# A change to a kernel

A Trainium2 kernel in Tile. Each change is traced through the code before it is run; then its result is given, and at the end why.

## The inputs

The reference program's inputs, by name, type and shape:

~~~text
x: float32 [4, 512, 256]
ctx_1024: float32 [4, 1601, 256]
L0_xattn_gamma_media: float32 [256]
L0_xattn_beta_media: float32 [256]
L0_xattn_gamma_lat: float32 [256]
L0_xattn_beta_lat: float32 [256]
L0_xattn_Wq: float32 [256, 1024]
L0_xattn_bq: float32 [1024]
L0_xattn_Wkv: float32 [256, 2048]
L0_xattn_bkv: float32 [2048]
L0_xattn_Wo: float32 [1024, 256]
L0_xattn_bo: float32 [256]
L0_ffn_w_router: float32 [256, 8]
L0_ffn_w1: float32 [8, 256, 1024]
L0_ffn_w2: float32 [8, 1024, 256]
L0_ffn_bias: float32 [1, 1, 256]
L1_xattn_Wq: float32 [256, 256]
L1_xattn_Wk: float32 [256, 256]
L1_xattn_Wv: float32 [256, 256]
L1_ffn_W1: float32 [8, 256, 1024]
L1_ffn_b1: float32 [8, 1024]
L1_ffn_W2: float32 [8, 1024, 256]
L1_ffn_b2: float32 [8, 256]
L1_ffn_Wr: float32 [256, 8]
L1_ffn_br: float32 [8]
~~~

## The kernel

This version passes the check below. Parts that the changes do not touch are left out, as marked.

~~~python
# ... lines 1 to 4 stand in the diff
from concourse._compat import with_exitstack
from concourse.masks import make_identity
F32 = mybir.dt.float32
I32 = mybir.dt.int32
AF = mybir.ActivationFunctionType
ALU = mybir.AluOpType
AX = mybir.AxisListType
PSUM = bass.MemoryType.PSUM
DRAM = bass.MemoryType.DRAM
P = 128
B, S, D = 4, 512, 256
M = 1601
NT = S // P
NX = B * NT
DC = D // P
# ... lines 20 to 22 left out
L = S + M
NJ = -(-L // P)
NM = -(-M // P)
TAIL = M - (NM - 1) * P
NB = -(-L // P)
# ... lines 28 to 30 left out
HG = P // DH1
E, FF = 8, 1024
FC = FF // P
CAP = 2 * B * S // E
SLOTS = E * CAP
CT = CAP // P
NOWHERE = 65536.0
T = B * S
G = 256
GR = G // P
# ... lines 41 to 47 stand in the diff
WIDE = WB2 + FC
def rows_of(i, n, tail):
    return tail if i == n - 1 else P
# ... lines 51 to 56 stand in the diff
    make_identity(nc, ident)
    flip = [0]
    def evacuate(dst, src):
# ... lines 60 to 64 left out
    def ln_moments(pool, src, n, tail=P, mv=None, some=None):
        if mv is None:
            mv = pool.tile([P, n, 2], F32, tag=f"mv{n}", name="mv")
            if tail < P:
                nc.vector.memset(mv, 1.0)
        for i in some or range(n):
            r = rows_of(i, n, tail)
            st = pool.tile([P, 6], F32, tag="bnst", name="st")
            nc.vector.bn_stats(st[:r], src[:r, i, :])
            nc.vector.bn_aggr(mv[:r, i, :], st[:r])
# ... lines 75 to 85 stand in the diff
        nc.vector.tensor_tensor(t, t, ve, ALU.mult)
        nc.vector.tensor_scalar(t, t, -0.5, 1.5, ALU.mult, ALU.add)
        nc.vector.tensor_tensor(rs, rs, t, ALU.mult)
        return mv, rs
    def ln_apply(dst, src, mv, rs, i, r=P):
        nc.vector.tensor_scalar(
            dst[:r, i, :], src[:r, i, :], mv[:r, i, 0:1], rs[:r, i : i + 1], ALU.subtract, ALU.mult
        )
    def layernorm(pool, dst, src, n):
        mv, rs = ln_stats(pool, src, n)
        for i in range(n):
            ln_apply(dst, src, mv, rs, i)
    def transposed(psum, tag, dst, src, n):
        for c in range(DC):
            tp = psum.tile([P, 4, P], F32, tag=tag, name="tp")
            for i in range(n):
                nc.tensor.transpose(tp[:, i, :], src[:, i, c * P : (c + 1) * P], ident)
            evacuate(dst[:, c, :], tp.rearrange("p i q -> p (i q)")[:, : n * P])
    x = [const.tile([P, NT, D], F32, name=f"x{b}") for b in range(B)]
# ... lines 105 to 107 left out
    slot_x = dram.tile([SLOTS, D], F32, name="slot_x")
    slot_y = dram.tile([SLOTS, D], F32, name="slot_y")
# ... lines 110 to 126 left out
    before = const.tile([P, P], F32, name="before")
# ... lines 128 to 139 left out
    slot = [const.tile([P, NX], I32, name=f"slot{k}") for k in range(2)]
    wr = const.tile([P, DC, E], F32, name="wr")
    bias = const.tile([P, D], F32, name="bias")
    def route(b, rt, psum, tag):
        xn = rt.tile([P, NT, D], F32, tag="xn", name="xn")
# ... lines 145 to 149 left out
        def spread(t):
            return t.unsqueeze(2).to_broadcast([P, NT, E])
# ... lines 152 to 155 left out
        def choose():
# ... lines 157 to 202 left out
            for k in range(2):
                off, at, mine = small("off"), small("at"), wide("mine")
                nc.vector.tensor_tensor(mine, hot[k], ps, ALU.mult)
                nc.vector.tensor_reduce(off, mine, AX.X, ALU.add)
                nc.vector.scalar_tensor_tensor(at, chosen[k], float(CAP), off, ALU.mult, ALU.add)
                nc.vector.tensor_scalar(off, off, float(CAP), NOWHERE, ALU.is_ge, ALU.mult)
                nc.vector.tensor_tensor(at, at, off, ALU.add)
                nc.vector.tensor_copy(slot[k][:, mine_b], at)
        def send():
            for t in range(NT):
                for k in range(2):
                    j = b * NT + t
                    nc.gpsimd.indirect_dma_start(
                        out=slot_x[:, :],
                        out_offset=bass.IndirectOffsetOnAxis(ap=slot[k][:, j : j + 1], axis=0),
                        in_=xn[:, t, :],
                        in_offset=None,
                        bounds_check=SLOTS - 1,
                        oob_is_err=False,
                    )
# ... lines 223 to 245 stand in the diff
                nc.vector.scalar_tensor_tensor(
                    xs, got[2 * t + k], prob[k][:, j : j + 1], xs, ALU.mult, ALU.add
                )
# ... lines 249 to 252 left out
    number_i = const.tile([P, NG], I32, name="number_i")
    nc.gpsimd.iota(number_i, pattern=[[1, NG]], base=0, channel_multiplier=0)
    number = const.tile([P, NG], F32, name="number")
    nc.vector.tensor_copy(number, number_i)
    full = const.tile([P, T // G], F32, name="full")
    nc.vector.tensor_scalar(full, number[:, : T // G], float(G), None, ALU.mult)
# ... lines 259 to 271 left out
    b2 = const.tile([E, D], F32, name="b2")
    def load_second():
        nc.sync.dma_start(wr2, a["Wr"].rearrange("(c p) e -> p c e", p=P))
        nc.sync.dma_start(rbias, a["br"].partition_broadcast(P))
        nc.sync.dma_start(b2, a["b2"])
    def clear_rows(empty):
        nc.gpsimd.memset(empty, 0.0)
        nc.gpsimd.memset(empty[:, :, D : D + 1], NOWHERE)
        for rows in (rows_a, rows_b):
            n = rows.shape[0]
            for i in range(0, n, 4 * P):
                some = rows[i : min(i + 4 * P, n), :]
                nc.sync.dma_start(
                    some.rearrange("(p r) d -> p r d", p=P), empty[:, : some.shape[0] // P, :]
                )
# ... lines 287 to 293 stand in the diff
                xb[:, t, :],
                mv[:, t, 0:1],
                rs[:, t : t + 1],
# ... lines 297 to 299 left out
            nc.vector.tensor_scalar(
                pay[:, t, D : D + 1], lane, float((b * NT + first + t) * P), None, ALU.add
            )
        xnT = two.tile([P, DC, n * P], F32, tag="xnT2", name="xnT2")
        yield
        transposed(psum, tag, xnT, pay, n)
        yield
        ps = psum.tile([P, n, E], F32, tag=tag, name="ps_l2")
# ... lines 308 to 316 left out
        def wide(name):
            return two.tile([P, n, E], F32, tag=name, name=name)
        def small(name):
# ... lines 320 to 326 stand in the diff
        nc.vector.tensor_tensor(lg, ps, rbias.unsqueeze(1).to_broadcast([P, n, E]), ALU.add)
        for t in range(n):
            nc.vector.max(top[:, t, :], lg[:, t, :])
# ... lines 330 to 341 stand in the diff
            cand, hk, ck = wide("cand2"), wide(f"hot2{k}"), small(f"ch2{k}")
            nc.vector.scalar_tensor_tensor(cand, rest, -64.0, iota[:, :n], ALU.mult, ALU.add)
            nc.vector.tensor_reduce(ck, cand, AX.X, ALU.min)
            nc.vector.tensor_tensor(hk, cand, spread(ck), ALU.is_equal)
            nc.vector.tensor_scalar(ck, ck, 64.0, None, ALU.add)
            nc.vector.tensor_tensor(rest, rest, hk, ALU.subtract)
            hot.append(hk)
            chosen.append(ck)
# ... lines 350 to 356 stand in the diff
            nc.vector.tensor_copy(earlier[:, t, :], taken2)
            nc.vector.tensor_tensor(taken2, taken2, cnt[:, t, :], ALU.add)
        ps = psum.tile([P, n, E], F32, tag=tag, name="ps_c2")
        flat = "p t e -> p (t e)"
        nc.tensor.matmul(
            ps.rearrange(flat), lhsT=before, rhs=cnt.rearrange(flat), start=True, stop=False
        )
# ... lines 364 to 370 stand in the diff
            off, place, at, out_of = small("off2"), wide("place"), small("at2"), small("out_of")
            nc.vector.tensor_tensor(place, hot[k], ps, ALU.mult)
            nc.vector.tensor_reduce(off, place, AX.X, ALU.add)
            if b < B - 1:
                for to, width, past in (
                    (place_a, G, ALU.is_ge),
                    (place_b, PLACES, ALU.is_lt),
                ):
                    nc.vector.tensor_scalar(out_of, off, float(G), NOWHERE, past, ALU.mult)
                    nc.vector.tensor_tensor(out_of, out_of, off, ALU.add)
                    nc.vector.scalar_tensor_tensor(
                        at, chosen[k], float(width), out_of, ALU.mult, ALU.add
                    )
                    nc.vector.tensor_copy(to[k][:, mine_b], at)
            else:
                nc.vector.scalar_tensor_tensor(
                    at, chosen[k], float(PLACES), off, ALU.mult, ALU.add
                )
# ... lines 389 to 394 stand in the diff
                    j = b * NT + first + t
                    nc.gpsimd.indirect_dma_start(
                        out=rows[:, :],
                        out_offset=bass.IndirectOffsetOnAxis(ap=at[k][:, j : j + 1], axis=0),
                        in_=pay[:, t, :],
                        in_offset=None,
# ... lines 401 to 425 stand in the diff
        rt = st.enter_context(tc.tile_pool(name="a_rt", bufs=1))
        two = st.enter_context(tc.tile_pool(name="a_two", bufs=2))
        ps_s = st.enter_context(tc.tile_pool(name="a_ps_s", bufs=1, space=PSUM))
        ps_t = st.enter_context(tc.tile_pool(name="a_ps_t", bufs=2, space=PSUM))
        ps_o = st.enter_context(tc.tile_pool(name="a_ps_o", bufs=1, space=PSUM))
# ... lines 431 to 438 left out
        ):
            for k, name in enumerate(names):
                nc.sync.dma_start(dst[:, k, :], a[name])
        nc.sync.dma_start(bo, a["bo"].partition_broadcast(P))
        kvin = one.tile([P, DC, NB, 4, 32], F32, name="kvin")
        nc.vector.memset(kvin[:, :, NB - 2 :, 3, :], 0.0)
        attns = [one.tile([P, LP], F32, name=f"attn{i}") for i in range(2)]
# ... lines 446 to 466 left out
        def keys_input(b, ctx_b):
            state = {}
# ... lines 469 to 472 left out
            def latents():
                state["lat"] = lat = one.tile([P, NT, D], F32, tag="lat", name="lat")
# ... lines 475 to 482 left out
            def group(src, n0, n, col, gb, tail, total):
                for c in range(DC):
                    tp = ps_t.tile([P, 4, P], F32, tag="t", name="tp")
# ... lines 486 to 493 left out
                    at = col
                    while at < col + width:
# ... lines 496 to 499 left out
                        if m <= 32:
                            to = kvin[:, c, c0, k, :m]
                        else:
                            to = kvin[:, c, c0 : c0 + m // 32, k, :]
                            of = of.rearrange("p (c i) -> p c i", i=32)
                        if c:
                            nc.scalar.activation(
# ... lines 507 to 510 left out
                                bias=gb[:, 1, c : c + 1],
# ... lines 512 to 645 left out
        ps = ps_t.tile([P, D], F32, tag="t", name="ps_bo")
# ... lines 647 to 663 left out
        later = [[] for _ in range(n_steps + 4)]
        tiles = {}
# ... lines 666 to 709 left out
                    tiles[n // 2, "of"] = (inv, h, b, t // 2)
# ... lines 711 to 717 left out
                    tiles["ps"] = ps_o.tile([P, 2 * P], F32, tag="o", name="ps_o")
# ... lines 719 to 722 left out
                            tiles["ps"],
                            tiles[p],
                            v_of[part],
                            tiles[p, "of"][1],
# ... lines 727 to 736 left out
                nc.scalar.copy(oT, tiles["ps"])
# ... lines 738 to 740 left out
    gat = ctx.enter_context(tc.tile_pool(name="gat", bufs=2 * NT))
# ... lines 742 to 746 left out
        w2 = wexp.tile([P, FC, D], F32, tag="w2", name="w2")
# ... lines 748 to 753 left out
    def keys_values(psum, tag, b, evacuate=evacuate):
# ... lines 755 to 785 left out
        steps = [lambda j0=j0: some_keys(0, j0) for j0 in range(0, M, 512)]
# ... lines 787 to 793 left out
    def expert(psum, pool, xT, w1, act):
        hT = pool.tile([P, FC, 512], F32, tag="hT", name="hT")
# ... lines 796 to 808 left out
        ps = psum.tile([P, D], F32, tag="y", name="ps_y")
# ... lines 810 to 818 left out
    with ExitStack() as st:
        two = st.enter_context(tc.tile_pool(name="b_two", bufs=2))
        rt = st.enter_context(tc.tile_pool(name="b_rt", bufs=1))
        ps_h = st.enter_context(tc.tile_pool(name="b_ps_h", bufs=3, space=PSUM))
        ps_y = st.enter_context(tc.tile_pool(name="b_ps_y", bufs=2, space=PSUM))
        ps_t = st.enter_context(tc.tile_pool(name="b_ps_t", bufs=2, space=PSUM))
        wexp = st.enter_context(tc.tile_pool(name="b_wexp", bufs=2))
# ... lines 826 to 831 left out
        kvs.append(run(keys_values(ps_h, "h", 1)))
        def gelu_tanh(dst, ps, f):
            nc.scalar.activation(dst, ps, AF.Gelu_apprx_tanh)
        def results(e, hT, w2):
            y = two.tile([P, CT, D], F32, tag="y", name="y")
            for t in range(CT):
                nc.vector.tensor_copy(y[:, t, :], expert_out(ps_y, hT, w2, t))
            nc.sync.dma_start(
                slot_y[e * CAP : (e + 1) * CAP, :].rearrange("(t p) d -> p t d", p=P), y
            )
        last = None
        for e in range(E):
            w1, w2 = w_next
            sx = two.tile([P, CT, D], F32, tag="sx", name="sx")
# ... lines 846 to 848 left out
            sxT = two.tile([P, DC, CAP], F32, tag="xT", name="sxT")
            transposed(ps_t, "t", sxT, sx, CT)
            hT = expert(ps_h, two, sxT, w1, gelu_tanh)
            if last:
                results(*last)
            last = (e, hT, w2)
# ... lines 855 to 861 stand in the diff
        two = st.enter_context(tc.tile_pool(name="c_two", bufs=2))
        six = st.enter_context(tc.tile_pool(name="c_six", bufs=6))
        ps_s = st.enter_context(tc.tile_pool(name="c_ps_s", bufs=3, space=PSUM))
        ps_o = st.enter_context(tc.tile_pool(name="c_ps_o", bufs=1, space=PSUM))
        ps_m = st.enter_context(tc.tile_pool(name="c_ps_m", bufs=1, space=PSUM))
        keyed = [one.tile([P, 2, M], F32, name=f"keyed{o}") for o in range(DC)]
        asked = [one.tile([P, 2, QH], F32, name=f"asked{i}") for i in range(3)]
        shift = [one.tile([P, 2, 2, P], F32, name=f"shift{i}") for i in range(2)]
        for t in shift + asked:
            nc.vector.memset(t, 0.0)
        for t in keyed:
            nc.scalar.activation(
                t, ones[:, 0:1].unsqueeze(1).to_broadcast([P, 2, M]), AF.Copy, scale=in_row[:, 0:1]
# ... lines 875 to 881 stand in the diff
            yield
            for o in range(DC):
                ps = ps_s.tile([P, 512], F32, tag="s", name="ps_q1")
# ... lines 885 to 893 left out
                yield
        units = []
        for b in range(B):
# ... lines 897 to 918 left out
        def maxima(u, g):
            b, o, f = units[u]
            t, k = divmod(g, HG)
            if g == 0:
                tops[u] = two.tile([P, 2, HG, HG], F32, tag="tops", name="tops")
            lo, hi = edges[k], edges[k + 1]
            q0 = f * QH + t * P
            pss = [ps_s.tile([P, 2, 512], F32, tag="s", name=f"ps_s{i}") for i in range(2)]
            for i in range(HG):
                rows = slice(i * DH1, (i + 1) * DH1)
                nc.tensor.matmul(
                    pss[i // 2][:, i % 2, : hi - lo],
                    lhsT=qTs[b][rows, o, q0 : q0 + P],
                    rhs=kvs[b][0][o][rows, lo:hi],
                    start=True,
                    stop=True,
                )
            for pair in range(2):
                nc.vector.tensor_reduce(
                    tops[u][:, t, 2 * pair : 2 * pair + 2, k],
                    pss[pair][:, :, : hi - lo],
                    AX.X,
                    ALU.max,
                )
# ... lines 943 to 952 left out
        def to_row(u):
            ps = ps_m.tile([P, 2, QH], F32, tag="m", name="ps_r")
            for pair in range(2):
                for t in range(2):
                    nc.tensor.transpose(
                        ps[:, pair, t * P : (t + 1) * P], shift[u % 2][:, t, pair, :], ident
                    )
            for r in (32, 96):
                nc.scalar.copy(asked[u % 3][r : r + 1], ps[r : r + 1])
# ... lines 962 to 984 left out
        def add_weights(u, j, pT):
            k = int(j in by_pool)
            if j in (0, by_pool[0]):
                return
            r = rows_of(j, NM, TAIL)
            to = sums[u, k][:r]
            (nc.gpsimd if k else nc.vector).tensor_tensor(to, to, pT[:r], ALU.add)
        def weigh(u, j, pT, ps):
            b, o, f = units[u]
            r = rows_of(j, NM, TAIL)
            for i in range(HG):
                h = o * HG + i
                pair, s = divmod(i, 2)
                nc.tensor.matmul(
# ... lines 999 to 1002 left out
                    stop=j == NM - 1,
                )
        def closing(u, ps):
            b, o, f = units[u]
            oT = two.tile([P, QH], F32, tag="oT", name="oT1")
            nc.scalar.copy(oT, ps)
            yield
            ps = ps_m.tile([P, QH], F32, tag="m", name="ps_n")
            for k in range(2):
                for i in range(HG):
                    pair, s = divmod(i, 2)
                    nc.tensor.matmul(
                        ps[i * DH1 : (i + 1) * DH1, :],
                        lhsT=ones[:, :DH1],
                        rhs=sums[u, k][:, s, pair * QH : (pair + 1) * QH],
# ... lines 1018 to 1024 stand in the diff
            ps = ps_m.tile([P, 2 * P + 2 * HG], F32, tag="m", name="tp_o")
            tp, tot = ps[:, : 2 * P], ps[:, 2 * P :]
            for t in range(2):
                nc.tensor.transpose(tp[:, t * P : (t + 1) * P], oT[:, t * P : (t + 1) * P], ident)
                nc.tensor.matmul(
                    tot[:, t * HG : (t + 1) * HG],
                    lhsT=by[:, t * P : (t + 1) * P],
                    rhs=ident[:, ::DH1],
# ... lines 1033 to 1039 stand in the diff
            nc.vector.tensor_tensor(
                got,
                tp.rearrange("p (h d) -> p h d", d=DH1),
                inv.unsqueeze(2).to_broadcast([P, 2 * HG, DH1]),
                ALU.mult,
            )
            xs = x[b][:, 2 * f : 2 * f + 2, o * P : (o + 1) * P]
            nc.vector.tensor_tensor(
                xs, xs, got.rearrange("p (t h) d -> p t (h d)", t=2), ALU.add
# ... lines 1049 to 1054 stand in the diff
            for k in range(count):
                put(step + k * every, lambda: next(gen, None))
# ... lines 1057 to 1080 stand in the diff
                    kvs.append(kv)
                    yield
                    for f in steps:
# ... lines 1084 to 1089 stand in the diff
            pass
# ... lines 1091 to 1132 stand in the diff
        two = st.enter_context(tc.tile_pool(name="d_two", bufs=2))
        three = st.enter_context(tc.tile_pool(name="d_three", bufs=3))
        four = st.enter_context(tc.tile_pool(name="d_four", bufs=4))
        five = st.enter_context(tc.tile_pool(name="d_five", bufs=5))
# ... lines 1137 to 1142 stand in the diff
            for r in range(GR):
# ... lines 1144 to 1157 stand in the diff
        def turned(rows, two=two):
            xT = two.tile([P, DC, G], F32, tag="xT2", name="xT2")
            tp = ps_t.tile([P, DC, GR, P], F32, tag="t", name="tp2")
            for c in range(DC):
                for r in range(GR):
                    nc.tensor.transpose(tp[:, c, r, :], rows[r][:, c * P : (c + 1) * P], ident)
            nc.vector.tensor_copy(xT, tp.rearrange("p c r q -> p c (r q)"))
            return xT
        def hidden(w, xT, two=two):
            hT = two.tile([P, FC, G], F32, tag="hT2", name="hT2")
            for f0 in range(0, FC, 2):
                ps = ps_h.tile([P, 2, G], F32, tag="h", name="ps_h2")
                for f in range(2):
                    for c in range(DC):
# ... lines 1172 to 1178 stand in the diff
                        )
                for f in range(2):
                    nc.scalar.activation(
# ... lines 1182 to 1188 stand in the diff
            ps = ps_y.tile([P, D], F32, tag="y", name="ps_y2")
            for f in range(FC):
# ... lines 1191 to 1218 stand in the diff
            ps = ps_t.tile([P, 2, E], F32, tag="t", name="ps_n")
            for k, t in enumerate((taken2, taken_a)):
                nc.tensor.matmul(ps[:, k, :], lhsT=ones, rhs=t, start=True, stop=True)
            ps_x = ps_t.tile([P, NX], F32, tag="t", name="ps_x")
            nc.tensor.matmul(ps_x, lhsT=ones, rhs=over, start=True, stop=True)
            count = one.tile([P, 2, E], F32, name="count")
            nc.vector.tensor_copy(count, ps)
            counts = one.tile([P, 2], F32, name="counts")
            nc.vector.tensor_reduce(counts[:, 1:], ps_x, AX.X, ALU.add)
            yield
            skip = one.tile([P, E], F32, name="skip")
            nc.vector.tensor_scalar(skip, count[:, 1, :], float(G), None, ALU.min)
            rest = one.tile([P, E], F32, name="rest")
            nc.vector.tensor_tensor(rest, count[:, 0, :], skip, ALU.subtract)
            steps = one.tile([P, E, T // G], F32, name="steps")
            nc.vector.tensor_tensor(
                steps, bc(rest, [P, E, T // G], 2), bc(full, [P, E, T // G], 1), ALU.is_gt
            )
            tiles = one.tile([P, E], F32, name="tiles")
            nc.vector.tensor_reduce(tiles, steps, AX.X, ALU.add)
            upto = one.tile([P, E], F32, name="upto")
            sums = one.tile([P, E, E], F32, name="sums")
# ... lines 1241 to 1257 left out
            mine = one.tile([P, NG, E], F32, name="mine2")
            nc.vector.tensor_scalar(mine, past, -1.0, 1.0, ALU.mult, ALU.add)
            nc.vector.tensor_tensor(mine[:, :, 1:], mine[:, :, 1:], past[:, :, : E - 1], ALU.mult)
            yield
            spent = one.tile([P, NG, E], F32, name="spent")
            x_at = one.tile([P, NG], F32, name="x_at")
            nc.vector.tensor_tensor(spent, past, bc(tiles, [P, NG, E], 1), ALU.mult)
            nc.vector.tensor_reduce(x_at, spent, AX.X, ALU.add)
            nc.vector.tensor_tensor(x_at, number, x_at, ALU.subtract)
            held = one.tile([P, NG], F32, name="held")
            nc.vector.tensor_scalar(held, which, float(E), float(G), ALU.is_lt, ALU.mult)
            nc.vector.tensor_tensor(x_at, x_at, held, ALU.mult)
            nc.vector.tensor_tensor(spent, mine, bc(skip, [P, NG, E], 1), ALU.mult)
            nc.vector.tensor_reduce(held, spent, AX.X, ALU.add)
            nc.vector.tensor_tensor(x_at, x_at, held, ALU.add)
            nc.vector.scalar_tensor_tensor(x_at, which, float(PLACES), x_at, ALU.mult, ALU.add)
            nc.vector.tensor_scalar(x_at, x_at, lane[:, 0:1], None, ALU.add)
            x_idx = one.tile([P, GR, NG], I32, name="x_idx")
            nc.vector.tensor_copy(x_idx[:, 0, :], x_at)
            for r in range(1, GR):
                nc.vector.tensor_scalar(x_at, x_at, float(P), None, ALU.add)
# ... lines 1279 to 1285 stand in the diff
                nc.gpsimd.indirect_dma_start(
                    out=got,
                    out_offset=None,
                    in_=rows_b[:, :],
                    in_offset=bass.IndirectOffsetOnAxis(
                        ap=state["x_idx"][:, r, i : i + 1], axis=0
                    ),
                    bounds_check=ROWS + G - 1,
# ... lines 1294 to 1302 stand in the diff
                bounds_check=E * P - 1,
                oob_is_err=False,
            )
            def share_of(to, weights):
# ... lines 1307 to 1313 stand in the diff
        rest = routing()
# ... lines 1315 to 1320 stand in the diff
        next(rest)
        here = ready(*fetched.pop(0))
# ... lines 1323 to 1349 stand in the diff
                    rows, acc = [], spare.tile([P, GR, D], F32, tag="acc", name="acc")
# ... lines 1351 to 1357 stand in the diff
                                out=got,
                                out_offset=None,
                                in_=of[:, :],
                                in_offset=bass.IndirectOffsetOnAxis(
                                    ap=at[0][:, j : j + 1], axis=0
                                ),
                                bounds_check=of.shape[0] - 1,
                                oob_is_err=False,
                            )
# ... lines 1367 to 1374 stand in the diff
                            nc.vector.scalar_tensor_tensor(
                                acc[:, r, :],
                                ps,
                                extra[:, b * NT + t0 + r, e : e + 1],
# ... lines 1379 to 1382 left out
                    for r in range(GR):
                        to = spare.tile([P, 1], I32, tag="to", name="to_t")
                        nc.vector.tensor_copy(to, rows[r][:, D : D + 1])
                        add_out(acc[:, r, :], to)
def _laid_out(inputs):
    import numpy as np
    def by_partition(v):
        return np.ascontiguousarray(np.asarray(v).reshape(-1, P).T)
    g = {k: np.asarray(v) for k, v in inputs.items()}
    bkv = g["L0_xattn_bkv"]
    a = {
# ... lines 1394 to 1414 left out
        "wall": np.concatenate(
# ... lines 1416 to 1420 left out
            axis=1,
# ... lines 1422 to 1443 left out
~~~

## The check

Each version is built for the chip and then run in the instruction-level simulator with its race detector on. The run must end, and the outputs must be finite and agree with the reference within bounds. A version can fail by a data race, a semaphore race, a deadlock, NaN or inf, wrong values, a read of memory that it has not written, or a refusal by the build. The simulator fills memory that was never written with NaN and refuses most reads of bytes that still belong to an earlier tile. Tile gives a tile its slot at its first write; tiles of one tag take their slots in the order in which the code first writes them, while other ready work may be reordered; a deadlock over slots is found when the kernel is built.

## Change 1, to the kernel above

~~~diff
--- before.py
+++ after.py
@@ -1,4 +1,4 @@
-from contextlib import ExitStack
+from contextlib import ExitStack, contextmanager
 import concourse.bass as bass
 import concourse.tile as tile
 from concourse import mybir
@@ -41,7 +41,7 @@
 PLACES = T + G
 ROWS = E * PLACES
 NG = (2 * T - 2 * G + E * (G - 1)) // G
-SURE = 12
+SURE = 13
 PAY = D + 1 + E
 WB1 = DC * FF
 WB2 = WB1 + FC * D
@@ -51,6 +51,27 @@
 @with_exitstack
 def xattn_ffn_twice(ctx: ExitStack, tc: tile.TileContext, a: dict, out: bass.AP):
     nc = tc.nc
+    @contextmanager
+    def in_order(*engines):
+        block = nc.cur_bb.bb
+        start = len(block.instructions)
+        yield
+        assert nc.cur_bb.bb is block
+        last = {}
+        for k, ins in enumerate(block.instructions):
+            if ins.engine not in {e.engine for e in engines}:
+                continue
+            if k >= start and ins.engine in last:
+                tc.add_manual_dep(
+                    ins,
+                    last[ins.engine].name,
+                    mybir.DependencyInfo(
+                        mybir.DependencyClass.NoSync, mybir.DependencyReason.DATA
+                    ),
+                    reason="in_order",
+                )
+            last[ins.engine] = ins
+    computing = (nc.tensor, nc.vector, nc.scalar, nc.gpsimd)
     const = ctx.enter_context(tc.tile_pool(name="const", bufs=1))
     dram = ctx.enter_context(tc.tile_pool(name="dram", bufs=1, space=DRAM))
     ident = const.tile([P, P], F32, name="ident")
@@ -75,11 +96,14 @@
         return mv
     def ln_stats(pool, src, n, tail=P):
         return ln_scale(pool, ln_moments(pool, src, n, tail), n)
-    def ln_scale(pool, mv, n):
+    def ln_root(pool, mv, n):
         ve = pool.tile([P, n], F32, tag=f"ve{n}", name="ve")
         nc.vector.tensor_scalar(ve, mv[:, :, 1], EPS, None, ALU.add)
         rs = pool.tile([P, n], F32, tag=f"rs{n}", name="rs")
         nc.scalar.activation(rs, ve, AF.Sqrt)
+        return ve, rs
+    def ln_scale(pool, mv, n, root=None):
+        ve, rs = root or ln_root(pool, mv, n)
         nc.vector.reciprocal(rs, rs)
         t = pool.tile([P, n], F32, tag=f"nt{n}", name="t")
         nc.vector.tensor_tensor(t, rs, rs, ALU.mult)
@@ -223,23 +247,22 @@
         return [normalize, choose, send]
     def collect(b):
         got = []
-        for t in range(NT):
-            for k in range(2):
-                j = b * NT + t
-                g = gat.tile([P, D], F32, tag="g", name="g")
-                nc.vector.memset(g, 0.0)
-                nc.gpsimd.indirect_dma_start(
-                    out=g,
-                    out_offset=None,
-                    in_=slot_y[:, :],
-                    in_offset=bass.IndirectOffsetOnAxis(ap=slot[k][:, j : j + 1], axis=0),
-                    bounds_check=SLOTS - 1,
-                    oob_is_err=False,
-                )
-                got.append(g)
-        return got
-    def add_collected(b, got):
-        for t in range(NT):
+        def one_of(t, k):
+            j = b * NT + t
+            g = gat.tile([P, D], F32, tag="g", name="g")
+            nc.vector.memset(g, 0.0)
+            nc.gpsimd.indirect_dma_start(
+                out=g,
+                out_offset=None,
+                in_=slot_y[:, :],
+                in_offset=bass.IndirectOffsetOnAxis(ap=slot[k][:, j : j + 1], axis=0),
+                bounds_check=SLOTS - 1,
+                oob_is_err=False,
+            )
+            got.append(g)
+        return got, [lambda t=t, k=k: one_of(t, k) for t in range(NT) for k in range(2)]
+    def add_collected(b, got, tiles=range(NT)):
+        for t in tiles:
             for k in range(2):
                 j = b * NT + t
                 xs = x[b][:, t, :]
@@ -287,7 +310,10 @@
     def route2(b, two, psum, tag, first=0, n=NT):
         xb = x[b][:, first : first + n, :]
         pay = two.tile([P, n, PAY], F32, tag="pay", name="pay")
-        mv, rs = ln_stats(two, xb, n)
+        mv = ln_moments(two, xb, n)
+        root = ln_root(two, mv, n)
+        yield
+        mv, rs = ln_scale(two, mv, n, root)
         for t in range(n):
             nc.vector.tensor_scalar(
                 pay[:, t, :D],
@@ -320,7 +346,6 @@
             return two.tile([P, n], F32, tag=name, name=name)
         def spread(t):
             return t.unsqueeze(2).to_broadcast([P, n, E])
-        yield
         lg, wb, keep, rest = wide("lg"), wide("wb"), wide("keep"), wide("rest")
         top = two.tile([P, n, 8], F32, tag="top8", name="top8")
         tot = small("totw")
@@ -330,12 +355,12 @@
         nc.vector.tensor_tensor(keep, lg, top[:, :, 1:2].to_broadcast([P, n, E]), ALU.is_ge)
         nc.vector.tensor_tensor(wb, lg, top[:, :, 0:1].to_broadcast([P, n, E]), ALU.subtract)
         nc.scalar.activation(wb, wb, AF.Exp)
+        yield
         nc.vector.tensor_tensor(wb, wb, keep, ALU.mult)
         nc.vector.tensor_reduce(tot, wb, AX.X, ALU.add)
         nc.vector.reciprocal(tot, tot)
         nc.vector.tensor_tensor(wb, wb, spread(tot), ALU.mult)
         nc.vector.tensor_copy(pay[:, :, D + 1 :], wb)
-        yield
         nc.vector.tensor_copy(rest, keep)
         hot, chosen = [], []
         for k in range(2):
@@ -350,7 +375,6 @@
         mine_b = slice(b * NT + first, b * NT + first + n)
         nc.vector.tensor_reduce(over[:, mine_b], rest, AX.X, ALU.add)
         nc.vector.tensor_tensor(extra[:, mine_b, :], rest, wb, ALU.mult)
-        yield
         cnt, earlier = wide("cnt2"), wide("earlier2")
         nc.vector.tensor_tensor(cnt, hot[0], hot[1], ALU.add)
         for t in range(n):
@@ -364,7 +388,6 @@
         nc.tensor.matmul(
             ps.rearrange(flat), lhsT=ones, rhs=earlier.rearrange(flat), start=False, stop=True
         )
-        yield
         if b == B - 2:
             nc.vector.tensor_copy(taken_a, taken2)
         for k in range(2):
@@ -389,6 +412,24 @@
                 nc.vector.tensor_copy(place_b[k][:, mine_b], at)
                 nc.vector.memset(place_a[k][:, mine_b], int(NOWHERE))
         yield
+        tp = psum.tile([P, 4, P], F32, tag=tag, name="tp_w")
+        for t in range(n):
+            nc.tensor.transpose(tp[:E, t, :], wb[:, t, :], ident)
+        wbT = two.tile([E, n * P], F32, tag="wbT", name="wbT")
+        nc.vector.tensor_copy(wbT, tp[:E, :n].rearrange("p i q -> p (i q)"))
+        for t0 in range(0, n, 2):
+            ps = psum.tile([P, 2, D], F32, tag=tag, name="ps_b2")
+            for k in range(2):
+                t = t0 + k
+                nc.tensor.matmul(
+                    ps[:, k, :], lhsT=wbT[:, t * P : (t + 1) * P], rhs=b2, start=True, stop=True
+                )
+            xs = xb[:, t0 : t0 + 2, :]
+            nc.vector.tensor_tensor(xs, xs, ps, ALU.add)
+            yield
+        nc.sync.dma_start(
+            out[b, first * P : (first + n) * P].rearrange("(t p) d -> p t d", p=P), xb
+        )
         for rows, at in ((rows_a, place_a), (rows_b, place_b))[b == B - 1 :]:
             for k in range(2):
                 for t in range(n):
@@ -401,25 +442,7 @@
                         bounds_check=E * G - 1 if rows is rows_a else ROWS - 1,
                         oob_is_err=False,
                     )
-                yield
-        yield
-        tp = psum.tile([P, 4, P], F32, tag=tag, name="tp_w")
-        for t in range(n):
-            nc.tensor.transpose(tp[:E, t, :], wb[:, t, :], ident)
-        wbT = two.tile([E, n * P], F32, tag="wbT", name="wbT")
-        nc.vector.tensor_copy(wbT, tp[:E, :n].rearrange("p i q -> p (i q)"))
-        for t0 in range(0, n, 2):
-            ps = psum.tile([P, 2, D], F32, tag=tag, name="ps_b2")
-            for k in range(2):
-                t = t0 + k
-                nc.tensor.matmul(
-                    ps[:, k, :], lhsT=wbT[:, t * P : (t + 1) * P], rhs=b2, start=True, stop=True
-                )
-            xs = xb[:, t0 : t0 + 2, :]
-            nc.vector.tensor_tensor(xs, xs, ps, ALU.add)
-        nc.sync.dma_start(
-            out[b, first * P : (first + n) * P].rearrange("(t p) d -> p t d", p=P), xb
-        )
+                    yield
     with ExitStack() as st:
         w = st.enter_context(tc.tile_pool(name="a_w", bufs=1))
         one = st.enter_context(tc.tile_pool(name="a_one", bufs=1))
@@ -855,7 +878,9 @@
             if e + 1 < E:
                 w_next = expert_weights(wexp, "w1", "w2", e + 1)
         results(*last)
-        got0 = collect(0)
+        got0, steps = collect(0)
+        for f in steps:
+            f()
     QH = 2 * P
     with ExitStack() as st:
         one = st.enter_context(tc.tile_pool(name="c_one", bufs=1))
@@ -875,7 +900,12 @@
             )
         def queries(b, qT):
             xn = one.tile([P, NT, D], F32, tag="xn", name="xn")
-            layernorm(two, xn, x[b], NT)
+            mv = ln_moments(two, x[b], NT)
+            root = ln_root(two, mv, NT)
+            yield
+            mv, rs = ln_scale(two, mv, NT, root)
+            for i in range(NT):
+                ln_apply(xn, x[b], mv, rs, i)
             yield
             xnT = one.tile([P, DC, S], F32, tag="xnT", name="xnT")
             transposed(ps_s, "s", xnT, xn, NT)
@@ -1018,7 +1048,6 @@
                         start=k == 0,
                         stop=k == 1,
                     )
-            yield
             by = one.tile([P, QH], F32, tag="by", name="by")
             nc.scalar.copy(by, ps)
             yield
@@ -1033,7 +1062,6 @@
                     start=True,
                     stop=True,
                 )
-            yield
             inv = two.tile([P, 2 * HG], F32, tag="inv", name="inv")
             nc.vector.reciprocal(inv, tot)
             got = one.tile([P, 2 * HG, DH1], F32, tag="got", name="got")
@@ -1049,6 +1077,12 @@
             )
         n_units, per_batch = len(units), 4 * NM
         at = {}
+        first_weights = []
+        def load_first_weights():
+            for i in range(0, WB1, D):
+                g = gat.tile([P, D], F32, tag="g", name="w_g")
+                nc.sync.dma_start(g, a["wall"][:P, i : i + D])
+                first_weights.append(g)
         def put(step, *fs):
             at.setdefault(step, []).extend(fs)
         def spread(step, gen, every=1, count=8):
@@ -1057,24 +1091,28 @@
         def begin(b):
             qTs[b] = two.tile([P, DC, S], F32, tag="qT", name="qT")
         for u in range(1, n_units):
-            for g in range(2 * HG):
-                put(NM * u - 5 - NM + (g * NM) // (2 * HG), lambda u=u, g=g: maxima(u, g))
             put(NM * u - 5, lambda u=u: negated(u))
-            put(NM * u - 3, lambda u=u: to_row(u))
+            put(NM * u - 4, lambda u=u: to_row(u))
             put(NM * u - 12, lambda u=u: load_queries(u))
         for b in range(B):
             s0 = per_batch * b
             if b:
                 put(s0 - 10, lambda b=b: load_keys(b, 0))
                 put(s0, lambda b=b: load_keys(b, 1))
-                spread(s0 + 12, route2(b - 1, one, ps_s, "s"), 3, 13)
+                spread(s0 + 10, route2(b - 1, one, ps_s, "s"), 2, 24)
             if b + 1 < B:
-                got = []
-                put(s0 + 1, lambda b=b, got=got: got.extend(collect(b + 1)), lambda b=b: begin(b + 1))
-                put(s0 + 16, lambda b=b, got=got: add_collected(b + 1, got))
+                put(s0 + 1, lambda b=b: begin(b + 1))
+                got, steps = collect(b + 1)
+                for k, f in enumerate(steps):
+                    put(s0 + 1 + k, f)
+                for t in range(NT):
+                    put(
+                        s0 + 14 + 2 * t,
+                        lambda b=b, got=got, t=t: add_collected(b + 1, got, (t,)),
+                    )
                 def later(b=b):
                     yield from queries(b + 1, qTs[b + 1])
-                spread(s0 + 18, later(), 2, 4)
+                spread(s0 + 22, later(), 2, 5)
             if 1 <= b and b + 1 < B:
                 def projected(b=b):
                     *kv, steps = keys_values(ps_s, "s", b + 1, nc.scalar.copy)
@@ -1084,6 +1122,7 @@
                         f()
                         yield
                 spread(s0 + 2, projected(), 2, 16)
+        put(per_batch * (B - 1) + 4, load_first_weights)
         add_collected(0, got0)
         begin(0)
         for _ in queries(0, qTs[0]):
@@ -1091,42 +1130,44 @@
         load_keys(0, 0)
         load_queries(0)
         load_keys(0, 1)
+        ordered = st.enter_context(in_order(*computing))
         for g in range(2 * HG):
             maxima(0, g)
         negated(0)
         to_row(0)
-        for step in sorted(k for k in at if k < 0):
-            for f in at.pop(step):
-                f()
+        ahead = {}
+        for u in range(1, n_units):
+            for g in range(2 * HG):
+                step = NM * u - 5 - NM + (g * NM) // (2 * HG)
+                ahead.setdefault(max(step, 0) // 2, []).append((u, g))
         held = []
-        to_add = []
-        to_close = None
-        for step in range(0, NM * n_units + 6, 2):
+        for step in range(0, NM * n_units + 10, 2):
+            first, *more = ahead.pop(step // 2, [None])
+            if first:
+                maxima(*first)
             fresh = []
             for k in range(step, step + 2):
                 u, j = divmod(k, NM)
                 if u < n_units:
                     fresh.append((u, j, weights(u, j)))
-            if to_close:
-                if next(to_close, 1):
-                    to_close = None
+            for g in more:
+                maxima(*g)
+            for h in held:
+                add_weights(*h)
             for uw, jw, pT in held:
                 if jw == 0:
                     ps_of = ps_o.tile([P, QH], F32, tag="o", name="ps_o1")
                 weigh(uw, jw, pT, ps_of)
                 if jw == NM - 1:
-                    to_close = closing(uw, ps_of)
-                    next(to_close)
-            for h in to_add:
-                add_weights(*h)
+                    ending = closing(uw, ps_of)
+                    next(ending)
+                    put(step + 4, lambda ending=ending: next(ending))
+                    put(step + 6, lambda ending=ending: next(ending, None))
             for k in range(step, step + 2):
                 for f in at.pop(k, []):
                     f()
-            held = to_add = fresh
-        if to_close:
-            for _ in to_close:
-                pass
-        assert not at, sorted(at)
+            held = fresh
+        assert not at and not ahead, (sorted(at), sorted(ahead))
     kvst.close()
     with ExitStack() as st:
         one = st.enter_context(tc.tile_pool(name="d_one", bufs=1))
@@ -1137,6 +1178,7 @@
         ps_h = st.enter_context(tc.tile_pool(name="d_ps_h", bufs=3, space=PSUM))
         ps_y = st.enter_context(tc.tile_pool(name="d_ps_y", bufs=2, space=PSUM))
         ps_t = st.enter_context(tc.tile_pool(name="d_ps_t", bufs=2, space=PSUM))
+        spare = st.enter_context(tc.tile_pool(name="d_spare", bufs=1))
         def told(rows, share_of):
             to = five.tile([P, GR], I32, tag="to", name="to")
             share = five.tile([P, GR], F32, tag="share", name="share")
@@ -1144,14 +1186,26 @@
                 nc.vector.tensor_copy(to[:, r : r + 1], rows[r][:, D : D + 1])
                 share_of(share[:, r : r + 1], rows[r][:, D + 1 :])
             return rows, to, share
+        def columns(t):
+            return lambda i, n: t[:, i : i + n]
         def first_tile(e):
             rows = []
             for r in range(GR):
                 got = three.tile([P, PAY], F32, tag=f"rows{r}", name=f"rows{r}")
                 nc.sync.dma_start(got, rows_a[e * G + r * P : e * G + (r + 1) * P, :])
                 rows.append(got)
-            w = four.tile([P, WIDE], F32, tag="w", name="w_e")
-            nc.sync.dma_start(w, a["wall"][e * P : (e + 1) * P, :])
+            if e == 0:
+                w2 = one.tile([P, WIDE - WB1], F32, name="w2_first")
+                nc.sync.dma_start(w2, a["wall"][:P, WB1:])
+                w = lambda i, n: (
+                    first_weights[i // D][:, i % D : i % D + n]
+                    if i < WB1
+                    else w2[:, i - WB1 : i - WB1 + n]
+                )
+            else:
+                t = four.tile([P, WIDE], F32, tag="w", name="w_e")
+                nc.sync.dma_start(t, a["wall"][e * P : (e + 1) * P, :])
+                w = columns(t)
             def share_of(to, weights):
                 nc.vector.tensor_copy(to, weights[:, e : e + 1])
             return w, rows, share_of
@@ -1172,7 +1226,7 @@
                         at = c * FF + (f0 + f) * P
                         nc.tensor.matmul(
                             ps[:, f, :],
-                            lhsT=w[:, at : at + P],
+                            lhsT=w(at, P),
                             rhs=xT[:, c, :],
                             start=c == 0,
                             stop=c == DC - 1,
@@ -1182,7 +1236,7 @@
                         hT[:, f0 + f, :],
                         ps[:, f, :],
                         AF.Gelu,
-                        bias=w[:, WB2 + f0 + f : WB2 + f0 + f + 1],
+                        bias=w(WB2 + f0 + f, 1),
                     )
             return hT
         def second(w, hT, r):
@@ -1191,28 +1245,28 @@
                 nc.tensor.matmul(
                     ps,
                     lhsT=hT[:, f, r * P : (r + 1) * P],
-                    rhs=w[:, WB1 + f * D : WB1 + (f + 1) * D],
+                    rhs=w(WB1 + f * D, D),
                     start=f == 0,
                     stop=f == FC - 1,
                 )
             return ps
         flat_out = out.rearrange("b s d -> (b s) d")
-        def add_out(y, to):
+        def add_out(y, to, n=T):
             nc.gpsimd.indirect_dma_start(
-                out=flat_out,
+                out=flat_out[:n, :],
                 out_offset=bass.IndirectOffsetOnAxis(ap=to, axis=0),
                 in_=y,
                 in_offset=None,
-                bounds_check=T - 1,
+                bounds_check=n - 1,
                 oob_is_err=False,
                 compute_op=ALU.add,
             )
-        def results(w, to, share, hT):
+        def results(w, to, share, hT, n=T):
             for r in range(GR):
                 ps = second(w, hT, r)
                 y = five.tile([P, D], F32, tag=f"y{r}", name=f"y{r}")
                 nc.vector.tensor_scalar(y, ps, share[:, r : r + 1], None, ALU.mult)
-                add_out(y, to[:, r : r + 1])
+                add_out(y, to[:, r : r + 1], n)
         def bc(t, shape, at):
             return t.unsqueeze(at).to_broadcast(shape)
         def table():
@@ -1279,7 +1333,7 @@
                 nc.vector.tensor_copy(x_idx[:, r, :], x_at)
             state.update(mine=mine, w_idx=w_idx, x_idx=x_idx, counts=counts_i)
         state = {}
-        def further_tile(i):
+        def further_tile(i, three=three, four=four):
             rows = []
             for r in range(GR):
                 got = three.tile([P, PAY], F32, tag=f"rows{r}", name=f"rows{r}")
@@ -1294,9 +1348,9 @@
                     oob_is_err=False,
                 )
                 rows.append(got)
-            w = four.tile([P, WIDE], F32, tag="w", name="w_e")
+            t = four.tile([P, WIDE], F32, tag="w", name="w_e")
             nc.gpsimd.indirect_dma_start(
-                out=w,
+                out=t,
                 out_offset=None,
                 in_=a["wall"],
                 in_offset=bass.IndirectOffsetOnAxis(ap=state["w_idx"][:, i : i + 1], axis=0),
@@ -1307,7 +1361,7 @@
                 of = two.tile([P, E], F32, tag="told", name="told")
                 nc.vector.tensor_tensor(of, weights, state["mine"][:, i, :], ALU.mult)
                 nc.vector.tensor_reduce(to, of, AX.X, ALU.add)
-            return w, rows, share_of
+            return columns(t), rows, share_of
         def routing():
             yield from route2(B - 1, two, ps_t, "t")
             yield from table()
@@ -1315,6 +1369,7 @@
         fetched = [first_tile(0), first_tile(1)]
         more = [lambda e=e: first_tile(e) for e in range(2, E)]
         more += [lambda i=i: further_tile(i) for i in range(SURE)]
+        more.append(lambda: further_tile(SURE, spare, spare))
         def ready(w, rows, share_of):
             return (w, turned(rows), *told(rows, share_of)[1:])
         last = None
@@ -1323,27 +1378,28 @@
         for i in range(E + SURE):
             w, xT, to, share = here
             hT = hidden(w, xT)
-            for _ in range(3):
+            for _ in range(2):
                 next(rest, None)
             if more:
                 fetched.append(more.pop(0)())
-            if fetched:
+            if i + 1 < E + SURE:
                 here = ready(*fetched.pop(0))
+            next(rest, None)
             if last:
                 results(*last)
-            last = (w, to, share, hT)
+            next(rest, None)
+            last = (w, to, share, hT, T - S if i < E else T)
         results(*last)
         assert next(rest, None) is None
-        n_tiles = tc.nc.values_load(state["counts"][0:1, 0:1], min_val=0, max_val=NG)
-        ties = tc.nc.values_load(state["counts"][0:1, 1:2], min_val=0, max_val=E * T)
-        def beyond(i):
+        n_tiles = nc.values_load(state["counts"][0:1, 0:1], min_val=0, max_val=NG)
+        ties = nc.values_load(state["counts"][0:1, 1:2], min_val=0, max_val=E * T)
+        def beyond(i, fetched=None):
             with tc.If(n_tiles > i):
-                w, xT, to, share = ready(*further_tile(i))
+                w, xT, to, share = ready(*(fetched or further_tile(i)))
                 results(w, to, share, hidden(w, xT))
                 if i + 1 < NG:
                     beyond(i + 1)
-        beyond(SURE)
-        spare = st.enter_context(tc.tile_pool(name="d_spare", bufs=1))
+        beyond(SURE, fetched.pop())
         with tc.If(ties > 0):
             for b in range(B):
                 for t0 in range(0, NT, GR):
@@ -1351,7 +1407,7 @@
                     nc.vector.memset(acc, 0.0)
                     for r in range(GR):
                         j = b * NT + t0 + r
-                        got = spare.tile([P, PAY], F32, tag=f"again{r}", name=f"again{r}")
+                        got = spare.tile([P, PAY], F32, tag=f"rows{r}", name=f"again{r}")
                         nc.vector.memset(got, 0.0)
                         for of, at in ((rows_a, place_a), (rows_b, place_b)):
                             nc.gpsimd.indirect_dma_start(
@@ -1367,8 +1423,9 @@
                         rows.append(got)
                     xT = turned(rows, spare)
                     for e in range(E):
-                        w = spare.tile([P, WIDE], F32, tag="w", name="w_t")
-                        nc.sync.dma_start(w, a["wall"][e * P : (e + 1) * P, :])
+                        t = spare.tile([P, WIDE], F32, tag="w", name="w_t")
+                        nc.sync.dma_start(t, a["wall"][e * P : (e + 1) * P, :])
+                        w = columns(t)
                         hT = hidden(w, xT, spare)
                         for r in range(GR):
                             ps = second(w, hT, r)
~~~

### Trace

1. Hunks in order.
- Import of `contextmanager`; `SURE` 12 to 13.
- `in_order`: NoSync manual edges among instructions of four engines.
- `ln_root` split from `ln_scale`; tags `ve{n}`, `rs{n}`.
- `collect` returns per-gather steps; tag `g` of `gat` (8 slots); `add_collected` takes `tiles`.
- `route2`: yields moved; bias matmul, add to `xb` and store to `out` precede the scatters; one yield per scatter.
- Phase b runs collect(0) steps at once.
- `queries` splits the layernorm; `closing` loses two yields.
- `load_first_weights`: tag `g` tiles filled from `wall`.
- Schedule steps changed; `in_order` entered; main loop rewritten with `ahead`, `ending`.
- Phase d: `spare` opened early, `columns`, `first_tile(0)` reads `first_weights` and `w2_first`; `w(i, n)` accessors; `add_out` with `n`; `further_tile(SURE, spare, spare)` prefetched; `beyond(SURE, fetched.pop())`; tie branch tag `rows{r}`.

2. Constants. NM = 13, NT = 4, per_batch = 52, T = 2048, PLACES = 2304, NG = (4096 − 512 + 8·255)//256 = 21, WB1 = 2048, WB2 = 4096, WIDE = 4104, PAY = 265. Units are (b, o, f) with DC = 2 and two halves, so 4 per batch, n_units = 16; last loop step 216.

3. `in_order` edges. The call is `tc.add_manual_dep(ins, last[ins.engine].name, ...)`, with `ins` later in program order than `last[...]`. The documented signature is `(from_inst, to_inst.name)`. Could the edge point backward? A dependency record stored on `ins` naming the earlier instruction makes `ins` follow it, which matches how `issue_after(ins)` adds an edge "to `ins`" from each later instruction. So each edge points at an earlier instruction, and no data cycle forms. The `assert nc.cur_bb.bb is block` holds as phase c prints no `If`. Pinning the order removes the scheduler's freedom, so slot waits must be met in program order; steps 4 to 7 test that.

4. Tag `g`. collect(0) takes 8 slots, read by `add_collected(0, got0)` before the loop. collect(b+1) writes at s0+1..s0+8; its readers run at s0+14, 16, 18, 20, well before the next s0+53. `got[2*t+k]` is filled by step s0+8 < s0+14. For b = 3 there is no collect; `load_first_weights` at step 160 writes 2048/256 = 8 tiles, after collect(3)'s readers at 118..124. All 8 slots are free, and they are read in phase d's `hidden`. `gat` is entered on `ctx`, so it outlives `kvst.close()`. No `g` tile is written later. On the sync queue these loads wait on past readers.

5. Main loop. Unit u starts at step 13u; `weights` for k is written in the pass of k, weighed in the next pass. The last tile of unit u, k = 13u+12, is weighed at pass start p+2, with puts at p+6 and p+8. For u = 15, k = 207, pass 206, weighed at 208, puts at 212 and 214 ≤ 216, so `at` empties. `closing` now has two yields: copy of `oT`; sums matmul with `by` copy; transposes with the update of `x`. Three `next` calls cover it; each `ps_m` tile is written and read within one segment, as is `to_row`'s, so the single `m` slot cannot be held across. `ps_o1` (one slot) is read by `nc.scalar.copy(oT, ps)` immediately, before the next unit's `jw == 0` matmul in program order.
`add_weights` now precedes `weigh` for the same `held`; both only read `pT`. `sums[u, k]` is read 4 steps after the weigh of j = 12. Its allocation is left out: whether unit u+1's sums share a slot with unit u's is not printed. The old code read them one pass after; the new code two passes after.

6. `maxima`. The steps are 13u−18+(13g)//8, last at 13u−7, before `negated(u)` at 13u−5; within a pass `at` runs last. For u = 1: −5, −4, −2, −1, 1 go to pass 0, and 3, 4, 6 to passes 1, 2, 3; `negated(1)` at 8. `tops` has 2 slots; unit 0's was read by `negated(0)`. `qTs[b+1]` is needed from step s0+52−18 = s0+34; `queries` has yields: two, one after the transpose, and one per o, giving 5 segments plus an empty tail; 5 calls at s0+22..30 finish them, where the old 4 yields took 4 calls. `x[b+1]` is complete at s0+20 before s0+22.

7. `route2(b−1)` at s0+10. The last unit of batch b−1 has k = s0−1, pass s0−2, weighed at s0, final segment at s0+6. So `x[b−1]` is final before s0+10. Yields: root, pay, xnT, exp, places, two bias, 2·2·4 = 16 scatters: 23, against 24 calls, the last at s0+56 (for b = 3: 212). Is a PSUM tile held over a yield? `ps_l2` is read by `lg` in its segment now; `ps_c2` likewise; `tp_w` goes to `wbT` before the first bias yield. Tags `mv4`, `ve4`, `rs4` in pool `one` are consumed at s0+12; `queries` uses pool `two`. The adds to `xb` come after `pay` is written from `xb`. Next route2 starts at s0+62, after the last scatter reads `pay`.

8. Phase d generator. route2(3) has 7 + 8 = 15 yields, and `table` two or more. Calls: 1 before the loop, 4 per trip. The first `further_tile(0)` is `more[6]`, popped in trip 6 after 1 + 24 + 2 = 27 calls, so `state` is set. `more` holds 6 + 13 + 1 = 20 entries, popped in trips 0..19; `ready` pops 1 + 20 of 22 fetched, leaving the spare one for `fetched.pop()`. Index 13 < NG = 21 is within `x_idx` and `w_idx`.

9. `w` accessor. `hidden` offsets are multiples of 128 below 2048; `i % D` is 0 or 128, plus 128 stays within 256 columns. `second` reads 2048..4095 and the bias 4096..4103, inside `w2_first`'s 2056 columns.

10. `add_out` with n = T − S = 1536 for the first E tiles. `rows_a` holds only batches 0..2 (`place_a` is NOWHERE for b = 3, and the scatter slice skips `rows_a`), and empty rows carry NOWHERE, dropped by `bounds_check`. The range 0..1535 excludes `out[3]`, so no conflict with its store. Further tiles use all T rows and are traced after that store, which falls on call 8, in trip 1.

11. Spare slots. The prefetched `rows0`, `rows1`, `w` in `spare` (one slot each) are written outside the `If` and read inside `If(n_tiles > 13)`. The tie branch reuses the tags afterwards, memsetting `got` before its gathers. The Trainium skill does not say how a release is placed for a conditional reader; the blocks are in sequence, so the reuse follows the read. Are the gathered tiles fully written? `lane` plus in-range places read cleared `rows_b`; if `w_idx` is out of range the tile is skipped, but it is then read only when n_tiles > 13. Tile 12 now runs unconditionally; its `which` may be E, and the `w_idx` lines are left out.
Space: `w2_first` adds 8224 bytes per partition; spare's total shrinks by two tags. The sum cannot be formed.

12. Weighing. No printed line gives a certain fault. Open risks: a slot deadlock under the pinned order through the unprinted `sums` allocation, phase d space, and tile 12's weights. The riskiest new access is the narrowed accumulate `flat_out[:n, :]`, closed by the scatter slice that skips `rows_a` for b = 3 and by `bounds_check=n - 1`. The forecast is a pass.

Verdict before the run: it passes the check (chance of passing: 62 in 100).

### Result

The version passed the check. It also gave the right result on a Trainium2 chip.

## Why change 1 passed

A near version deadlocked:

~~~text
DeadlockException: Deadlock detected!
Tile rows0_17035 (needed by I-17034, BassTileConditionalBlock from kernel.py::1395) is waiting for a slot of tag 'rows0' (without tag= or offset=, a tile's tag is its name) of pool 'd_three' (bufs=3); only 2 of that tag's slots are held (by rows0_16777, rows0_16948), but this control-flow block can't start until as many are free as its body uses.
If the tiles on a line above must be live at the same time, raise bufs= for their tag or give some of them another tag.
  line 1497, in kernel: with tile.TileContext(nc) as tc:
~~~

From that version to this one:

~~~diff
--- before.py
+++ after.py
@@ -1179,4 +1179,5 @@
         ps_y = st.enter_context(tc.tile_pool(name="d_ps_y", bufs=2, space=PSUM))
         ps_t = st.enter_context(tc.tile_pool(name="d_ps_t", bufs=2, space=PSUM))
+        spare = st.enter_context(tc.tile_pool(name="d_spare", bufs=1))
         def told(rows, share_of):
             to = five.tile([P, GR], I32, tag="to", name="to")
@@ -1333,5 +1334,5 @@
             state.update(mine=mine, w_idx=w_idx, x_idx=x_idx, counts=counts_i)
         state = {}
-        def further_tile(i):
+        def further_tile(i, three=three, four=four):
             rows = []
             for r in range(GR):
@@ -1368,5 +1369,6 @@
         fetched = [first_tile(0), first_tile(1)]
         more = [lambda e=e: first_tile(e) for e in range(2, E)]
-        more += [lambda i=i: further_tile(i) for i in range(SURE + 1)]
+        more += [lambda i=i: further_tile(i) for i in range(SURE)]
+        more.append(lambda: further_tile(SURE, spare, spare))
         def ready(w, rows, share_of):
             return (w, turned(rows), *told(rows, share_of)[1:])
@@ -1392,13 +1394,11 @@
         n_tiles = nc.values_load(state["counts"][0:1, 0:1], min_val=0, max_val=NG)
         ties = nc.values_load(state["counts"][0:1, 1:2], min_val=0, max_val=E * T)
-        def beyond(i, fetched):
+        def beyond(i, fetched=None):
             with tc.If(n_tiles > i):
-                ahead = further_tile(i + 1) if i + 1 < NG else None
-                w, xT, to, share = ready(*fetched)
+                w, xT, to, share = ready(*(fetched or further_tile(i)))
                 results(w, to, share, hidden(w, xT))
-                if ahead:
-                    beyond(i + 1, ahead)
+                if i + 1 < NG:
+                    beyond(i + 1)
         beyond(SURE, fetched.pop())
-        spare = st.enter_context(tc.tile_pool(name="d_spare", bufs=1))
         with tc.If(ties > 0):
             for b in range(B):
@@ -1408,5 +1408,5 @@
                     for r in range(GR):
                         j = b * NT + t0 + r
-                        got = spare.tile([P, PAY], F32, tag=f"again{r}", name=f"again{r}")
+                        got = spare.tile([P, PAY], F32, tag=f"rows{r}", name=f"again{r}")
                         nc.vector.memset(got, 0.0)
                         for of, at in ((rows_a, place_a), (rows_b, place_b)):
~~~

The most fragile place is tile 13 (`SURE`), which is gathered before `with tc.If(n_tiles > i):` and read only inside it. Its `rows0`, `rows1` and `w` tiles stay live while the block waits to start.

The deciding rule comes from the message: a control-flow block "can't start until as many are free as its body uses".

In the near version, `further_tile(i) for i in range(SURE + 1)` put tile 13 into `d_three` (bufs=3). The body then took more `rows0` tiles through `ahead = further_tile(i + 1)`. The message shows `rows0_17035` waiting with 2 slots held, by `rows0_16777` and `rows0_16948`; one of these is likely tile 13's. A tile written before a block and read inside it keeps its slot until that block ends, so tile 13's `rows0` slot stayed held at the nested `tc.If`, and the build reported a deadlock.

Here `more.append(lambda: further_tile(SURE, spare, spare))` places tile 13 in `d_spare`, opened before the loop. It holds no slot of `d_three` or `d_four`. Every other tile of those tags is read before the block, and `fetched or further_tile(i)` writes and reads each later tile within one block. Dropping `ahead` and moving to `spare` were not run separately.

The tie block reuses tag `rows{r}` in `spare`, after the last reader of tile 13. The kernel before the change had no prefetch for the `If`: `beyond` gathered inside it.

The trace in hindsight. Right forecast, wrong riskiest place: step 12 chose `flat_out[:n, :]`. Step 11 looked at the spare prefetch but never asked whether the `If` could get its slots, and on the release of its tiles it said only that "The Trainium skill does not say" and that the blocks are in sequence.

One false count is in step 11: "spare's total shrinks by two tags". Renaming `again{r}` to `rows{r}` leaves the tag count unchanged, since the prefetch shares those tags and `w`.

Step 3 guessed at builder behaviour. Steps 2, 5, 8 and 11 rested on left-out lines: the unit count, `sums`, the yields in `table`, and `w_idx`.

The pass settles edge direction, `sums` slots and phase d space; it settles tile 12's weights only for the test inputs.

To carry over. When a change fetches a tile before a `tc.If` and reads it inside, check whether the block's body allocates from the same pool tag. The block, or one nested in it, starts only once enough slots of that tag are free, so count the slots still held against `bufs`.
